# A change to a kernel

A Trainium2 kernel in raw Bass. Each change is traced through the code before it is run; then its result is given, and at the end why.

## The inputs

From the reference program:

~~~python
kernel_name = 'mk_decoder_postln_d1_seqx_r4_b1d858'
~~~

The reference program's inputs, by name, type and shape:

~~~text
x: float32 [4, 512, 512]
ctx_1024: float32 [4, 512, 256]
L0_attn_W_in: float32 [512, 2048]
L0_attn_conv_kernel: float32 [1024, 1, 4]
L0_attn_conv_bias: float32 [1024]
L0_attn_W_x: float32 [1024, 160]
L0_attn_W_dt: float32 [128, 1024]
L0_attn_b_dt: float32 [1024]
L0_attn_W_out: float32 [1024, 512]
L0_attn_A_log: float32 [1024, 16]
L0_attn_D: float32 [1024]
L0_xattn_Wq: float32 [128, 256]
L0_xattn_bq: float32 [128]
L0_xattn_Wk: float32 [128, 256]
L0_xattn_bk: float32 [128]
L0_ffn_weight: float32 [512, 512]
L0_ffn_bias: float32 [512]
~~~

## The kernel

This version passes the check below. Parts that the changes do not touch are left out, as marked.

~~~python
from contextlib import ExitStack
import concourse.bass as bass
from concourse import mybir
ALU = mybir.AluOpType
ACT = mybir.ActivationFunctionType
F32 = mybir.dt.float32
BF16 = mybir.dt.bfloat16
AX_X = mybir.AxisListType.X
P = 128
NB = 4
T = 512
H = 512
KH = H // P
E = 1024
NE = E // P
N = 16
TR = 128
KC = 4
CT = 256
NQ = 4
NJ = N // 4
NH = 2
JH = NJ // NH
UNITS = NE * NQ
TT = T // P
BANKS = 4
REPS = 4
STAGED = 1
RING = 6
TEMPS = 2
QMAX = 127.0
ROUND = 12582912.0
EPS = 1e-5
LAST = NB - 1
EARLY = 6
REST = {"wo": [2, 5, 6, 7], "q": [1], "k": [3], "en": [8, 9, 11, 12], "at": [10, 11, 13, 14],
        "xt": [13, 14, 16, 18], "av": [15, 17, 19, 21], "qt": [18, 20, 22, 24], "ff": [19, 21, 23, 25]}
REST_BESIDE = {"q": [22], "k": [22], "en": [23, 23, 26, 27], "at": [26, 27, 28, 29], "wp": [27, 28, 29, 30]}
REST_AFTER = {"wo": [3, 4, 5, 6], "xt": [5, 6, 7, 8], "av": [6, 7, 8, 9], "qt": [9, 10, 11, 12],
              "ff": [10, 11, 12, 13]}
HID_AT = [9, 10, 13, 14, 17, 18, 21, 22]
CONV_AT = [10, 11, 14, 15, 18, 19, 22, 23]
DT_AT = 25
BC_AT = 26
Z_AT = 2
GATE_AT = 3
SUM_AT = 0
FINISH_AT = 1
AHEAD = 4
NORM_LAG = 1
QUANT_LAG = 2
CTX_AT_LAST = 10
W_OUT_AT_LAST = 23
def items(b, g):
    keys = []
    after = b + 1 < NB
    n = NE * b + g // 4
    table = REST_AFTER if b == NB else REST
    def rest(kb, table, kinds):
        for kind in kinds:
            keys.extend((kind, kb, i) for i, at in enumerate(table.get(kind, ())) if at == g)
    if b >= 1:
        rest(b - 1, table, ("wo", "q", "k", "at", "en"))
    if (g % 4 == Z_AT and 0 <= n + 2 < NB * NE and n != -1) or (b, g) == (-1, 28):
        keys.append(("z", (n + 2) // NE, (n + 2) % NE))
    if after and b >= 0:
        keys.extend(("c", b + 1, i) for i, at in enumerate(CONV_AT) if at == g)
    if after:
        keys.extend(("h", b + 1, i) for i, at in enumerate(HID_AT) if at == g)
    if b >= 1:
        rest(b - 1, table, ("xt", "av", "qt", "ff"))
    if b == LAST:
        rest(b, REST_BESIDE, ("q", "k", "at", "en", "wp"))
    if after and g == DT_AT:
        keys.append(("dt", b + 1, 0))
    if after and g == BC_AT:
        keys.append(("bc", b + 1, 0))
    if after and b >= 0 and g == BC_AT + 1:
        keys.append(("bs", b + 1, 0))
    if g % 4 == GATE_AT and 0 <= n < NB * NE:
        keys.append(("g", n // NE, n % NE))
    if b == -1 and g in (28, 29):
        keys += [("w", 0, 2 * (g - 28)), ("w", 0, 2 * (g - 28) + 1)]
    if b == -1 and g == 30:
        keys.append(("ws", 0, 0))
    if g % 4 == SUM_AT and 0 <= n - 1 < NB * NE:
        keys.append(("y", (n - 1) // NE, (n - 1) % NE))
    return keys
STEPS = [(b, g) for b in range(-1, NB + 1) for g in range(UNITS)]
def norm_order():
    return [key for b, g in STEPS for key in items(b, g) if key[0] in ("wo", "av", "ff")]
def decoder_layer(nc, x, xT, ctxT, w_in, w_conv, conv_k, conv_b, w_x, w_dt, b_dt, w_out, a_log, d_skip,
# ... lines 93 to 98 left out
    norm_keys = norm_order()
    norm = {key: n for n, key in enumerate(norm_keys)}
    bc_dram = nc.dram_tensor("bc_rows", [NB, 2 * N, T], F32).ap()
    with ExitStack() as ctx:
        def sb(name, shape, dt=F32):
            return ctx.enter_context(nc.sbuf_tensor(name, shape, dt))
        def sem(name):
            return ctx.enter_context(nc.semaphore(name))
# ... lines 107 to 109 left out
        ident = sb("ident", [P, P])
# ... lines 111 to 113 left out
        cb = sb("cb", [P, NE])
        bdt = sb("bdt", [P, NE])
        Dsk = sb("Dsk", [P, NE])
        bqk = sb("bqk", [P, 2])
        ones = sb("ones", [P, 1])
        neghalf = sb("neghalf", [P, 1])
        unround = sb("unround", [P, 1])
        rounder = sb("rounder", [P, 1])
        Ddiag = sb("Ddiag", [P, NE, P])
# ... lines 123 to 126 left out
        hs = sb("hs", [P, 2, NE, T])
        steps = sb("steps", [P, 3, 2, T])
# ... lines 129 to 138 left out
        Wout = wide[:]
        x1T = wide[:, 0:KH, :]
# ... lines 141 to 152 left out
        rows_of = [x1[:]] * LAST + [hs_spare[:, KH:2 * KH, :]]
        attT_of = [attT] * LAST + [hs_spare[:, 0:KH, :]]
# ... lines 155 to 162 left out
        squares = sb("squares", [P, H], BF16)
        rowsum = sb("rowsum", [P, 4])
        rowsq = sb("rowsq", [P, 4])
        eps = sb("eps", [P, 1])
        var = sb("var", [P, 4])
        rstd = sb("rstd", [P, 4])
        nmean = sb("nmean", [P, 4])
        nmax = sb("nmax", [P, 2])
        esum = sb("esum", [P, 2])
# ... lines 172 to 174 left out
        dBu = ctx.enter_context(nc.psum_tensor("dBu", [P, NJ, 512], F32))
        G = [ctx.enter_context(nc.psum_tensor(f"dense{i}", [P, 512], F32)) for i in range(BANKS)]
# ... lines 177 to 184 left out
        s_xr = sem("x_loaded")
        s_ctx = sem("ctx_loaded")
        s_bias = sem("ffn_bias_loaded")
        s_maskset = sem("maskset")
        s_masks = sem("masks")
# ... lines 190 to 196 left out
        s_hs = sem("hs_ready")
# ... lines 198 to 200 left out
        s_bb = sem("b_spread")
        s_cc = sem("c_spread")
        s_dt = sem("steps_ready")
        s_du = sem("step_inputs_ready")
        s_gate = sem("gate_ready")
        s_rep = [sem(f"rep_loaded{i}") for i in range(REPS)]
        s_dA = sem("dA_ready")
        s_mul = sem("dBu_done")
        s_scan = sem("scan_done")
        s_p = sem("cs_done")
        s_dd = sem("d_on_diagonal")
        s_y = sem("y_ready")
        s_mx = sem("score_max")
        s_ex = sem("score_exp")
        s_rs = sem("score_sum_inverted")
        s_xi = sem("row_scale_inverted")
        s_att = sem("att_ready")
        s_sum = sem("row_sum_ready")
        s_mean = sem("mean_ready")
        s_sq = sem("row_squares_summed")
        s_var = sem("variance_ready")
        s_rstd = sem("rstd_ready")
        s_ln1 = sem("ln1_done")
        s_ln2 = sem("ln2_done")
# ... lines 225 to 229 left out
        def bank(key):
            if key[0] in ("dt", "bc") and key[1] == 0:
                return dBu[:, ("dt", "bc").index(key[0]), :]
            return G[turn[key][0]][:]
        def product_done(eng, key):
            slot, n = turn[key]
            eng.wait_ge(s_full[slot], n + 1)
        def product_read(eng, key):
            slot, n = turn[key]
            eng.wait_ge(s_free[slot], n + 1)
        def spread_at(eng, u, loaded, c, buffer):
            b, k = u // UNITS, u % UNITS
            if b and k < STAGED:
                if k == 0:
                    eng.wait_ge(s_st, 16 * 8 * b)
                return stage[c]
            if k == (STAGED if b else 0):
                eng.wait_ge(loaded, 16 * 4 * (b + 1))
            return buffer
        def normalized(eng, key):
            kind, b, i = key
            eng.wait_ge({"wo": s_ln1, "av": s_ln2, "ff": s_ln3}[kind], TT * b + i + 1)
        block = ctx.enter_context(nc.Block())
        @block.sync
        def _(sp):
            def load_w(n):
                if n >= len(wuse):
                    return
                if n >= 3:
                    product_done(sp, wuse[n - 3])
                kind, _, i = wuse[n]
                src = w_conv[i] if kind == "c" else w_in[i + (NE if kind == "g" else 0)]
                sp.dma_start(Win[:, n % 3], src).then_inc(s_win[n % 3], 16)
            def load_xT(b):
                if b >= 2:
                    product_done(sp, ("g", b - 2, NE - 1))
                sp.dma_start(xTs[:, b % 2], xT[b].rearrange("(k p) t -> p k t", p=P)).then_inc(s_xT, 16)
            def load_wx(b):
                if b:
                    product_done(sp, ("av", b - 2, TT - 1) if b >= 2 else ("ws", 0, 0))
                sp.dma_start(Wx, w_x.rearrange("(e p) n -> p e n", p=P)).then_inc(s_wx, 16)
            def load_w_out():
                sp.dma_start(wide[:], w_out.rearrange("(e p) n -> p e n", p=P)).then_inc(s_wout, 16)
            def load_bc(b, c, dst, done):
                sp.wait_ge(s_bcw, 16 * (b + 1))
                rows = bc_dram[b].rearrange("(c j n) t -> c n j t", c=2, n=4)
                for n in range(4):
                    sp.dma_start(dst[32 * n:32 * n + 32, :, :],
                                 rows[c, n:n + 1].to_broadcast([32, NJ, T])).then_inc(done, 16)
            def repeat(u):
                n, q = u // NQ, u % NQ
                sp.wait_ge(s_du, n + 1)
                if u >= REPS:
                    sp.wait_ge(s_dA, NJ * (u - REPS + 1))
                    sp.wait_ge(s_mul, NH * (u - REPS + 1))
                for c in range(4):
                    sp.dma_start(rep[32 * c:32 * c + 32, u % REPS],
                                 steps[32 * q:32 * q + 32, n % 3]).then_inc(s_rep[u % REPS], 16)
            load_w(0)
            load_xT(0)
# ... lines 290 to 296 left out
            for b, g in STEPS:
# ... lines 298 to 312 left out
                    sp.wait_ge(s_bc, b + 2)
                    sp.dma_start(bc_dram[b + 1], bc_s[0:2 * N, :]).then_inc(s_bcw, 16)
                ff_at = (REST_AFTER if b == NB else REST)["ff"]
                if b >= 1 and g - NORM_LAG - 1 in ff_at:
                    i = ff_at.index(g - NORM_LAG - 1)
                    sp.wait_ge(s_ln3, TT * (b - 1) + i + 1)
                    sp.dma_start(out[b - 1, i * P:(i + 1) * P, :], rows_of[b - 1][:, i, :]).then_inc(s_out, 16)
                if b >= 1 and g == STAGED - 1 and b <= LAST:
                    sp.wait_ge(s_mul, NH * (UNITS * b + STAGED))
# ... lines 322 to 344 left out
                if b + 1 < NB and g == UNITS - 1:
                    for c, dst in enumerate((Bb, Cb)):
# ... lines 347 to 349 left out
                        if b < 0 and c == 0:
                            for first in range(REPS):
                                repeat(first)
            sp.wait_ge(s_out, 16 * TT * NB)
        @block.gpsimd
        def _(pool):
            for dst in (ident, sel):
                nc.gpsimd.memset(dst[:], 0.0).then_inc(s_maskset, 1)
            nc.gpsimd.memset(ones[:], 1.0).then_inc(s_masks, 1)
            nc.gpsimd.memset(unround[:], -ROUND).then_inc(s_masks, 1)
            nc.gpsimd.memset(rounder[:], ROUND).then_inc(s_masks, 1)
            nc.gpsimd.memset(eps[:], EPS).then_inc(s_masks, 1)
            nc.gpsimd.memset(neghalf[:], -0.5).then_inc(s_maskset, 1)
            pool.wait_ge(s_maskset, 3)
            nc.gpsimd.affine_select(out=ident[:], in_=ident[:], compare_op=ALU.not_equal, fill=1.0,
                                    base=0, pattern=[[-1, P]], channel_multiplier=1).then_inc(s_masks, 1)
            for n, d in enumerate(range(-3, 4)):
                if n:
                    pool.wait_ge(s_masks, 5 + n)
                nc.gpsimd.affine_select(out=sel[:], in_=sel[:], compare_op=ALU.not_equal, fill=1.0,
                                        base=32 * d, pattern=[[-1, P]], channel_multiplier=1).then_inc(s_masks, 1)
            def weigh_states(u, h):
                C = spread_at(pool, u, s_cc, 1, Cb)
                pool.wait_ge(s_scan, NH * u + h + 1)
                if h and u + 1 < NB * UNITS:
                    pool.wait_ge(s_mul, NH * (u + 2))
                j = slice(JH * h, JH * h + JH)
                s = st[:, u % RING, j, :]
                nc.gpsimd.tensor_tensor(s, s, C[:, j, :], ALU.mult).then_inc(s_p, 1)
            rows = []
            for b, g in STEPS:
                u = UNITS * b + g + 1
                scanned = 0 <= u < NB * UNITS
                if scanned:
                    weigh_states(u, 0)
                for key in rows:
                    n = norm[key]
                    c = slice(n % 4, n % 4 + 1)
                    pool.wait_ge(s_var, n + 1)
                    nc.gpsimd.tensor_tensor(rstd[:, c], var[:, c], neghalf[:], ALU.pow).then_inc(s_rstd, 1)
                    pool.wait_ge(s_rstd, 2 * n + 1)
                    nc.gpsimd.tensor_tensor(nmean[:, c], nmean[:, c], rstd[:, c], ALU.mult).then_inc(s_rstd, 1)
                rows = []
                for key in items(b, g):
                    kind, kb, i = key
                    n = NE * kb + i
                    if kind == "z":
                        pool.wait_ge(s_dt, n + 1)
                        pool.wait_ge(s_hs, n + 1)
                        nc.gpsimd.tensor_tensor(steps[:, n % 3, 1, :], steps[:, n % 3, 0, :], hs[:, kb % 2, i, :],
                                                ALU.mult).then_inc(s_du, 1)
                    elif kind == "qt":
                        pool.wait_ge(s_xq, TT * kb + i + 1)
                        pool.wait_ge(s_bias, 16 * min(kb + 1, LAST))
                        x_i = rows_of[kb][:, i, :]
                        nc.gpsimd.tensor_tensor(x_i, x_i, bias_bc, ALU.add).then_inc(s_xb, 1)
                    if key in norm:
                        rows.append(key)
                if scanned:
                    weigh_states(u, 1)
        NMASKS = 4 + 1 + 7
        @block.scalar
        def _(act):
            act.dma_start(Aneg[:], a_log).then_inc(s_act_c, 16)
            act.dma_start(bdt[:], b_dt).then_inc(s_act_c, 16)
            act.dma_start(Dsk[:], d_skip).then_inc(s_act_c, 16)
            act.dma_start(bqk[:, 0:1], bq).then_inc(s_act_c, 16)
            act.dma_start(bqk[:, 1:2], bk).then_inc(s_act_c, 16)
            act.wait_ge(s_act_c, 80)
            nc.scalar.activation(Aneg[:], Aneg[:], ACT.Exp).then_inc(s_ae, 1)
            def full(key):
                product_done(act, key)
                return bank(key), s_free[turn[key][0]]
            def temp_slot(key):
                m = temp[key]
                if m >= TEMPS:
                    kind, b, i = temp_keys[m - TEMPS]
                    if kind == "g":
                        act.wait_ge(s_y, NE * b + i + 1)
                    else:
                        act.wait_ge(s_hs, i + 1)
                return ta[:, m % TEMPS, :]
            def hid_front(b, i):
                ps, _ = full(("h", b, i))
                a = temp_slot(("h", b, i))
                if i == 0:
                    act.wait_ge(s_conv_c, 32)
                nc.scalar.activation(a, ps, ACT.Identity, scale=ck[:, i, KC - 1:KC],
                                     bias=cb[:, i:i + 1]).then_inc(s_c0, 1)
            def hid_back(b, i):
                m = temp[("h", b, i)] % TEMPS
                act.wait_ge(s_conv, NE * b + i + 1)
                nc.scalar.activation(hs[:, b % 2, i, :], ta[:, m, :], ACT.Silu).then_inc(s_hs, 1)
            def projected(b, i):
                n = NE * (b - 1) + i
                ps, free = full(("h", b, i))
                if n:
                    product_done(act, ("c", (n - 1) // NE + 1, (n - 1) % NE))
                nc.scalar.copy(pj[:], ps).then_inc(free, 1)
            def convolved(b, i):
                ps, free = full(("c", b, i))
                nc.scalar.activation(hs[:, b % 2, i, :], ps, ACT.Silu, bias=cb[:, i:i + 1]).then_inc(s_hs, 1)
                act.wait_ge(s_hs, NE * b + i + 1)
                act.sem_inc(free, 1)
            def soft(b, e):
                n = NE * b + e
                ps, free = full(("z", b, e))
                if n >= 3:
                    act.wait_ge(s_dA, NJ * NQ * (n - 2))
                    act.wait_ge(s_du, n - 2)
                nc.scalar.activation(steps[:, n % 3, 0, :], ps, ACT.Softplus, bias=bdt[:, e:e + 1]).then_inc(s_dt, 1)
                act.wait_ge(s_dt, n + 1)
                act.sem_inc(free, 1)
            def exps(u, j):
                if j == 0:
                    act.wait_ge(s_rep[u % REPS], 64 * (u // REPS + 1))
                    if u < 2:
                        act.wait_ge(s_prep, 1)
                if u >= 2:
                    act.wait_ge(s_scan, NH * (u - 2) + j // JH + 1)
                nc.scalar.activation(dA[:, u % 2, j, 1:T], rep[:, u % REPS, 0, 1:T], ACT.Exp,
                                     scale=Aneg[:, u % UNITS, j:j + 1]).then_inc(s_dA, 1)
            def copied(key, dst, view):
                ps, free = full(key)
                nc.scalar.copy(dst, view(ps)).then_inc(free, 1)
            def wide_rows(ps):
                return ps.rearrange("p (k t) -> p k t", k=KH)
            def integers(key, dst):
                ps, free = full(key)
                nc.scalar.activation(dst, wide_rows(ps), ACT.Identity, bias=unround[:, 0:1]).then_inc(free, 1)
            def moments(key):
                n = norm[key]
                c = slice(n % 4, n % 4 + 1)
                act.wait_ge(s_sum, n + 1)
                nc.scalar.activation(nmean[:, c], rowsum[:, c], ACT.Identity, scale=-1 / H).then_inc(s_mean, 1)
                act.wait_ge(s_mean, n + 1)
                if n:
                    act.wait_ge(s_sq, n)
                nc.scalar.activation(squares[:], rows_of[key[1]][:, key[2], :], ACT.Square, bias=nmean[:, c],
                                     accum_out=rowsq[:, c]).then_inc(s_sq, 1)
                act.wait_ge(s_sq, n + 1)
                nc.scalar.activation(var[:, c], rowsq[:, c], ACT.Identity, scale=1 / H,
                                     bias=eps[:, 0:1]).then_inc(s_var, 1)
            def normalize(key):
                n = norm[key]
                x_i = rows_of[key[1]][:, key[2], :]
                act.wait_ge(s_rstd, 2 * n + 2)
                nc.scalar.activation(x_i, x_i, ACT.Identity, scale=rstd[:, n % 4:n % 4 + 1],
                                     bias=nmean[:, n % 4:n % 4 + 1]
                                     ).then_inc({"wo": s_ln1, "av": s_ln2, "ff": s_ln3}[key[0]], 1)
            def weigh(b, i):
                act.wait_ge(s_rs, TT * b + i + 1)
                a = att_of[b][:, i % 2, :]
                nc.scalar.activation(a, a, ACT.Identity, scale=rsum[:, i % 2:i % 2 + 1]).then_inc(s_att, 1)
            def quantize(b, i):
                act.wait_ge(s_xi, TT * b + i + 1)
                if i >= 2:
                    product_done(act, ("qt", b, i - 2))
                nc.scalar.activation(xq[:, i % 2, :], rows_of[b][:, i, :], ACT.Identity, scale=xinv[:, i:i + 1],
                                     bias=rounder[:, 0:1]).then_inc(s_xq, 1)
            act.wait_ge(s_masks, NMASKS)
            for e in range(NE):
# ... lines 512 to 515 left out
            for s, (b, g) in enumerate(STEPS):
# ... lines 517 to 529 left out
                        quantize(*key[1:])
                for kind, kb, i in items(b, g):
                    key = (kind, kb, i)
                    if key in norm:
                        norms.setdefault(s + NORM_LAG, []).append(("moments", key))
                        ends.setdefault(s + NORM_LAG, []).append(key)
                    if kind == "av":
                        norms.setdefault(s + QUANT_LAG, []).append(("quantize", key))
                    if kind == "en":
# ... lines 539 to 547 left out
                        soft(kb, i)
                    elif kind == "g":
                        ps, free = full(key)
                        nc.scalar.activation(temp_slot(key), ps, ACT.Silu).then_inc(s_gate, 1)
                        act.wait_ge(s_gate, NE * kb + i + 1)
                        act.sem_inc(free, 1)
                    elif kind == "w":
                        integers(key, WfT[:, :, i * P:(i + 1) * P])
                    elif kind == "ws":
# ... lines 557 to 566 left out
                    elif kind in "qk":
                        n = "qk".index(kind)
                        ps, free = full(key)
                        nc.scalar.activation(qk_of[kb][n], ps, ACT.Identity, bias=bqk[:, n:n + 1]).then_inc(free, 1)
                    elif kind == "en":
                        act.wait_ge(s_mx, TT * kb + i + 1)
                        if i >= 2:
                            product_done(act, ("at", kb, i - 2))
                        ps, free = full(key)
                        nc.scalar.activation(att_of[kb][:, i % 2, :], ps, ACT.Exp, bias=nmax[:, i % 2:i % 2 + 1],
                                             accum_out=esum[:, i % 2:i % 2 + 1]).then_inc(s_ex, 1)
                        act.wait_ge(s_ex, TT * kb + i + 1)
                        act.sem_inc(free, 1)
                    elif kind == "at":
                        copied(key, attT_of[kb][:, :, i * P:(i + 1) * P], wide_rows)
                    elif kind == "xt":
# ... lines 583 to 588 left out
        def _(dve):
            V = nc.vector
            chain = [0]
            def link(ins):
                chain[0] += 1
                ins.then_inc(s_chain, 1)
                dve.wait_ge(s_chain, chain[0])
            def full(key):
                product_done(dve, key)
                return bank(key), s_free[turn[key][0]]
            def rounded(dst, src, inverse):
                return V.tensor_scalar(dst, src, inverse, ROUND, ALU.mult, ALU.add)
            def add_rows(key, x_i, ps):
                n = norm[key]
                if n >= 4:
                    normalized(dve, norm_keys[n - 4])
                V.scalar_tensor_tensor(x_i, ps, 1.0, x_i, ALU.mult, ALU.add,
                                       accum_out=rowsum[:, n % 4:n % 4 + 1]).then_inc(s_sum, 1)
                dve.wait_ge(s_sum, n + 1)
            def hid_front(b, i):
                ps, free = full(("h", b, i))
                c = ta[:, temp[("h", b, i)] % TEMPS, :]
                dve.wait_ge(s_c0, NE * b + i + 1)
                for k in range(1, KC):
                    link(V.scalar_tensor_tensor(c[:, k:T], ps[:, 0:T - k], ck[:, i, KC - 1 - k:KC - k],
                                                c[:, k:T], ALU.mult, ALU.add))
                dve.sem_inc(s_conv, 1)
                dve.sem_inc(free, 1)
            def finish(b, e):
                ps, free = full(("y", b, e))
                dve.wait_ge(s_gate, NE * b + e + 1)
                V.tensor_tensor(hs[:, b % 2, e, :], ps, ta[:, temp[("g", b, e)] % TEMPS, :],
                                ALU.mult).then_inc(s_y, 1)
                dve.wait_ge(s_y, NE * b + e + 1)
                dve.sem_inc(free, 1)
            def unit(u):
                dve.wait_ge(s_rep[u % REPS], 64 * (u // REPS + 1))
                B = spread_at(dve, u, s_bb, 0, Bb)
                if u >= RING:
                    n = (u - RING) // NQ
                    product_done(dve, ("y", n // NE, n % NE))
                for h in range(NH):
                    j = slice(JH * h, JH * h + JH)
                    if u:
                        dve.wait_ge(s_scan, NH * (u - 1) + h + 1)
                    V.tensor_tensor(dBu[:, j, :], rep[:, u % REPS, 1:2, :].to_broadcast([P, JH, T]), B[:, j, :],
                                    ALU.mult).then_inc(s_mul, 1)
                for h in range(NH):
                    j = slice(JH * h, JH * h + JH)
                    dve.wait_ge(s_mul, NH * u + h + 1)
                    dve.wait_ge(s_dA, NJ * u + JH * (h + 1))
                    V.tensor_tensor_scan(st[:, u % RING, j, :].rearrange("p j t -> p (j t)"),
                                         dA[:, u % 2, j, :].rearrange("p j t -> p (j t)"),
                                         dBu[:, j, :].rearrange("p j t -> p (j t)"), 0.0,
                                         ALU.mult, ALU.add).then_inc(s_scan, 1)
# ... lines 644 to 662 left out
            dve.wait_ge(s_ae, 1)
            V.tensor_scalar(Aneg[:], Aneg[:], -1.0, None, ALU.mult).then_inc(s_prep, 1)
            norms = {}
            for s, (b, g) in enumerate(STEPS):
# ... lines 667 to 672 left out
                    finish(n // NE, n % NE)
                for kind, kb, i in norms.pop(s, []):
                    key = (kind, kb, i)
                    x_i = rows_of[kb][:, i, :] if kind in ("wp", "wo", "av", "ff") else None
                    if kind == "en":
                        dve.wait_ge(s_ex, TT * kb + i + 1)
                        if i >= 2:
                            dve.wait_ge(s_att, TT * kb + i - 1)
                        V.reciprocal(rsum[:, i % 2:i % 2 + 1], esum[:, i % 2:i % 2 + 1]).then_inc(s_rs, 1)
                    else:
                        normalized(dve, key)
                        sc = xsc[:, i:i + 1]
                        link(V.tensor_reduce(sc, x_i, AX_X, ALU.max, apply_absolute_value=True))
                        link(V.tensor_scalar(sc, sc, 1 / QMAX, 1e-12, ALU.mult, ALU.max))
                        if kb:
                            dve.wait_ge(s_xq, TT * (kb - 1) + i + 1)
                        V.reciprocal(xinv[:, i:i + 1], sc).then_inc(s_xi, 1)
                for kind, kb, i in items(b, g):
                    key = (kind, kb, i)
                    x_i = rows_of[kb][:, i, :] if kind in ("wp", "wo", "av", "ff") else None
                    if kind == "h" and kb == 0:
                        hid_front(kb, i)
                    elif kind == "en":
                        ps, _ = full(key)
                        if i >= 2:
                            dve.wait_ge(s_ex, TT * kb + i - 1)
                        V.tensor_reduce(nmax[:, i % 2:i % 2 + 1], ps, AX_X, ALU.max, negate=True).then_inc(s_mx, 1)
                        norms.setdefault(s + 1, []).append(key)
                    elif kind in ("wp", "wo", "av"):
                        if kind in ("wp", "wo") and i == 0:
                            dve.wait_ge(s_xr, 16 * (kb + 1))
                        ps, free = full(key)
                        if kind == "wp":
                            link(V.tensor_tensor(x_i, ps, x_i, ALU.add))
                        else:
                            add_rows(key, x_i, ps)
                        dve.sem_inc(free, 1)
                        if kind == "av":
                            norms.setdefault(s + QUANT_LAG, []).append(key)
                    elif kind == "ff":
                        ps, free = full(key)
                        if kb == 0 and i == 0:
                            product_read(dve, ("ws", 0, 0))
                        link(V.scalar_tensor_tensor(ps, ps, xsc[:, i:i + 1], ws_bc[:], ALU.mult, ALU.mult))
                        dve.wait_ge(s_xb, TT * kb + i + 1)
                        add_rows(key, x_i, ps)
                        dve.sem_inc(free, 1)
        @block.tensor
        def _(pe):
            def bank_of(key):
                slot, n = turn[key]
                if n:
                    pe.wait_ge(s_free[slot], n)
                return bank(key), s_full[slot]
            def product(key, pairs, rows=P):
                ps, done = bank_of(key)
                for n, (lhsT, rhs) in enumerate(pairs):
                    mm = nc.tensor.matmul(ps[0:rows, :], lhsT, rhs, start=n == 0, stop=n == len(pairs) - 1)
                mm.then_inc(done, 1)
            def first_x_product(e):
                if e == 0:
                    pe.wait_ge(s_wx, 16)
                pe.wait_ge(s_hs, e + 1)
                for key, n0, rows in ((("dt", 0, 0), 0, TR), (("bc", 0, 0), TR, 2 * N)):
                    ps, done = bank_of(key) if e == NE - 1 else (bank(key), None)
                    mm = nc.tensor.matmul(ps[0:rows, :], Wx[:, e, n0:n0 + rows], hs[:, 0, e, :],
                                          start=e == 0, stop=e == NE - 1)
                    if e == NE - 1:
                        mm.then_inc(done, 1)
            def turned(key, src):
                ps, done = bank_of(key)
                for k in range(KH):
                    mm = nc.tensor.transpose(ps[:, k * P:(k + 1) * P], src[:, k * P:(k + 1) * P], ident[:])
                mm.then_inc(done, 1)
# ... lines 747 to 760 left out
            for b, g in STEPS:
                for kind, kb, i in items(b, g):
# ... lines 763 to 785 left out
                        pass
                    elif kind == "dt":
                        pe.wait_ge(s_wx, 16 * (kb + 1))
                        pe.wait_ge(s_hs, NE * (kb + 1))
                        product(key, [(Wx[:, e, 0:TR], hs[:, kb % 2, e, :]) for e in range(NE)])
                    elif kind == "bc":
                        ps, done = bank_of(key)
# ... lines 793 to 808 left out
                    elif kind == "ws":
                        pe.wait_ge(s_wq, KH + 1)
                        ps, done = bank_of(key)
                        for k in range(KH):
# ... lines 813 to 815 left out
                    elif kind in ("wp", "wo"):
                        first = EARLY if kb == LAST and kind == "wo" else 0
                        end = EARLY if kind == "wp" else NE
                        if i == 0:
                            pe.wait_ge(s_wout, 16 * (kb + 1))
                            pe.wait_ge(s_y, NE * kb + end)
                        product(key, [(hs[:, kb % 2, e, cols], Wout[:, e, :]) for e in range(first, end)])
                    elif kind in "qk":
                        pe.wait_ge(s_ctx, 48 * (kb + 1))
                        product(key, [(Wqk_of[kb][:, "qk".index(kind), k, :], cT_of[kb][:, k, :]) for k in range(CT // P)])
                    elif kind == "en":
# ... lines 827 to 830 left out
                    elif kind == "at":
                        pe.wait_ge(s_att, TT * kb + i + 1)
                        turned(key, att_of[kb][:, i % 2, :])
                    elif kind == "xt":
                        pe.wait_ge(s_ln1, TT * kb + i + 1)
                        turned(key, rows_of[kb][:, i, :])
                    elif kind == "av":
                        product_read(pe, ("xt", kb, i))
                        if i == 0:
                            product_read(pe, ("at", kb, TT - 1))
                        product(key, [(x1T[:, k, cols], attT_of[kb][:, k, :]) for k in range(KH)])
                    elif kind == "qt":
                        pe.wait_ge(s_xq, TT * kb + i + 1)
                        turned(key, xq[:, i % 2, :])
                    elif kind == "y":
# ... lines 846 to 849 left out
_OUT = ((4, 512, 512), "float32")
def kernel(**inputs):
# ... lines 852 to 855 left out
    def columns(v):
        return v.reshape(-1, P).T
# ... lines 858 to 883 left out
    aps = [nc.dram_tensor(k, v.shape, mybir.dt.from_np(v.dtype), kind="ExternalInput").ap()
           for k, v in arrays.items()]
    out = nc.dram_tensor("out", _OUT[0], F32, kind="ExternalOutput").ap()
# ... lines 887 to 890 left out
~~~

## The check

Each version is built for the chip and then run in the instruction-level simulator with its race detector on. The run must end, and the outputs must be finite and agree with the reference within bounds. A version can fail by a data race, a semaphore race, a deadlock, NaN or inf, wrong values, a read of memory that it has not written, or a refusal by the build. The simulator fills memory that was never written with NaN and refuses most reads of bytes that still belong to an earlier tile. The race detector takes semaphore waits and drains, with what follows from them, as order. Queue order serves between TensorE's matmuls and transposes, except in the row-tile case below; on another engine it does not order a compute instruction's write after an earlier compute instruction's read, whatever the distance. It also counts as data races, when nothing orders them, two engines on one PSUM bank and 32-partition quadrant, reads included; two matmuls from different row tiles of one tiling mode into one bank and quadrant; and two Pool instructions in which different Q7 cores both read or both write the same 16 partitions, the cores being counted from each operand's start partition. A wait on an engine's compute instruction covers its earlier compute instructions. Most reads of SBUF or PSUM bytes last written under another tensor's name are refused, padding included.

## Change 1, to the kernel above

~~~diff
--- before.py
+++ after.py
@@ -115,8 +115,6 @@
         bdt = sb("bdt", [P, NE])
         Dsk = sb("Dsk", [P, NE])
         bqk = sb("bqk", [P, 2])
-        ones = sb("ones", [P, 1])
-        neghalf = sb("neghalf", [P, 1])
         unround = sb("unround", [P, 1])
         rounder = sb("rounder", [P, 1])
         Ddiag = sb("Ddiag", [P, NE, P])
@@ -163,8 +161,7 @@
         squares = sb("squares", [P, H], BF16)
         rowsum = sb("rowsum", [P, 4])
         rowsq = sb("rowsq", [P, 4])
-        eps = sb("eps", [P, 1])
-        var = sb("var", [P, 4])
+        scaled = sb("scaled", [P, 4])
         rstd = sb("rstd", [P, 4])
         nmean = sb("nmean", [P, 4])
         nmax = sb("nmax", [P, 2])
@@ -201,24 +198,20 @@
         s_bb = sem("b_spread")
         s_cc = sem("c_spread")
         s_dt = sem("steps_ready")
-        s_du = sem("step_inputs_ready")
-        s_gate = sem("gate_ready")
         s_rep = [sem(f"rep_loaded{i}") for i in range(REPS)]
         s_dA = sem("dA_ready")
         s_mul = sem("dBu_done")
         s_scan = sem("scan_done")
         s_p = sem("cs_done")
         s_dd = sem("d_on_diagonal")
-        s_y = sem("y_ready")
         s_mx = sem("score_max")
-        s_ex = sem("score_exp")
         s_rs = sem("score_sum_inverted")
         s_xi = sem("row_scale_inverted")
         s_att = sem("att_ready")
-        s_sum = sem("row_sum_ready")
+        s_raw = sem("rows_and_sum_ready")
         s_mean = sem("mean_ready")
+        s_cent = sem("row_offset_ready")
         s_sq = sem("row_squares_summed")
-        s_var = sem("variance_ready")
         s_rstd = sem("rstd_ready")
         s_ln1 = sem("ln1_done")
         s_ln2 = sem("ln2_done")
@@ -237,6 +230,11 @@
         def product_read(eng, key):
             slot, n = turn[key]
             eng.wait_ge(s_free[slot], n + 1)
+        def hidden_ready(eng, b, e):
+            if b:
+                product_read(eng, ("c", b, e))
+            else:
+                eng.wait_ge(s_hs, e + 1)
         def spread_at(eng, u, loaded, c, buffer):
             b, k = u // UNITS, u % UNITS
             if b and k < STAGED:
@@ -278,7 +276,7 @@
                                  rows[c, n:n + 1].to_broadcast([32, NJ, T])).then_inc(done, 16)
             def repeat(u):
                 n, q = u // NQ, u % NQ
-                sp.wait_ge(s_du, n + 1)
+                product_read(sp, ("z", n // NE, n % NE))
                 if u >= REPS:
                     sp.wait_ge(s_dA, NJ * (u - REPS + 1))
                     sp.wait_ge(s_mul, NH * (u - REPS + 1))
@@ -313,8 +311,8 @@
                     sp.wait_ge(s_bc, b + 2)
                     sp.dma_start(bc_dram[b + 1], bc_s[0:2 * N, :]).then_inc(s_bcw, 16)
                 ff_at = (REST_AFTER if b == NB else REST)["ff"]
-                if b >= 1 and g - NORM_LAG - 1 in ff_at:
-                    i = ff_at.index(g - NORM_LAG - 1)
+                if b >= 1 and g - NORM_LAG - 2 in ff_at:
+                    i = ff_at.index(g - NORM_LAG - 2)
                     sp.wait_ge(s_ln3, TT * (b - 1) + i + 1)
                     sp.dma_start(out[b - 1, i * P:(i + 1) * P, :], rows_of[b - 1][:, i, :]).then_inc(s_out, 16)
                 if b >= 1 and g == STAGED - 1 and b <= LAST:
@@ -355,17 +353,14 @@
         def _(pool):
             for dst in (ident, sel):
                 nc.gpsimd.memset(dst[:], 0.0).then_inc(s_maskset, 1)
-            nc.gpsimd.memset(ones[:], 1.0).then_inc(s_masks, 1)
             nc.gpsimd.memset(unround[:], -ROUND).then_inc(s_masks, 1)
             nc.gpsimd.memset(rounder[:], ROUND).then_inc(s_masks, 1)
-            nc.gpsimd.memset(eps[:], EPS).then_inc(s_masks, 1)
-            nc.gpsimd.memset(neghalf[:], -0.5).then_inc(s_maskset, 1)
-            pool.wait_ge(s_maskset, 3)
+            pool.wait_ge(s_maskset, 2)
             nc.gpsimd.affine_select(out=ident[:], in_=ident[:], compare_op=ALU.not_equal, fill=1.0,
                                     base=0, pattern=[[-1, P]], channel_multiplier=1).then_inc(s_masks, 1)
             for n, d in enumerate(range(-3, 4)):
                 if n:
-                    pool.wait_ge(s_masks, 5 + n)
+                    pool.wait_ge(s_masks, 3 + n)
                 nc.gpsimd.affine_select(out=sel[:], in_=sel[:], compare_op=ALU.not_equal, fill=1.0,
                                         base=32 * d, pattern=[[-1, P]], channel_multiplier=1).then_inc(s_masks, 1)
             def weigh_states(u, h):
@@ -376,38 +371,29 @@
                 j = slice(JH * h, JH * h + JH)
                 s = st[:, u % RING, j, :]
                 nc.gpsimd.tensor_tensor(s, s, C[:, j, :], ALU.mult).then_inc(s_p, 1)
-            rows = []
-            for b, g in STEPS:
+            rows = {}
+            for s, (b, g) in enumerate(STEPS):
                 u = UNITS * b + g + 1
                 scanned = 0 <= u < NB * UNITS
                 if scanned:
                     weigh_states(u, 0)
-                for key in rows:
+                for key in rows.pop(s, []):
                     n = norm[key]
                     c = slice(n % 4, n % 4 + 1)
-                    pool.wait_ge(s_var, n + 1)
-                    nc.gpsimd.tensor_tensor(rstd[:, c], var[:, c], neghalf[:], ALU.pow).then_inc(s_rstd, 1)
-                    pool.wait_ge(s_rstd, 2 * n + 1)
-                    nc.gpsimd.tensor_tensor(nmean[:, c], nmean[:, c], rstd[:, c], ALU.mult).then_inc(s_rstd, 1)
-                rows = []
+                    pool.wait_ge(s_sq, n + 1)
+                    nc.gpsimd.tensor_scalar(rstd[:, c], rowsq[:, c], EPS, -0.5, ALU.add, ALU.pow).then_inc(s_rstd, 1)
                 for key in items(b, g):
                     kind, kb, i = key
-                    n = NE * kb + i
-                    if kind == "z":
-                        pool.wait_ge(s_dt, n + 1)
-                        pool.wait_ge(s_hs, n + 1)
-                        nc.gpsimd.tensor_tensor(steps[:, n % 3, 1, :], steps[:, n % 3, 0, :], hs[:, kb % 2, i, :],
-                                                ALU.mult).then_inc(s_du, 1)
-                    elif kind == "qt":
+                    if kind == "qt":
                         pool.wait_ge(s_xq, TT * kb + i + 1)
                         pool.wait_ge(s_bias, 16 * min(kb + 1, LAST))
                         x_i = rows_of[kb][:, i, :]
                         nc.gpsimd.tensor_tensor(x_i, x_i, bias_bc, ALU.add).then_inc(s_xb, 1)
                     if key in norm:
-                        rows.append(key)
+                        rows.setdefault(s + NORM_LAG + (kind == "ff"), []).append(key)
                 if scanned:
                     weigh_states(u, 1)
-        NMASKS = 4 + 1 + 7
+        NMASKS = 2 + 1 + 7
         @block.scalar
         def _(act):
             act.dma_start(Aneg[:], a_log).then_inc(s_act_c, 16)
@@ -425,7 +411,7 @@
                 if m >= TEMPS:
                     kind, b, i = temp_keys[m - TEMPS]
                     if kind == "g":
-                        act.wait_ge(s_y, NE * b + i + 1)
+                        product_read(act, ("y", b, i))
                     else:
                         act.wait_ge(s_hs, i + 1)
                 return ta[:, m % TEMPS, :]
@@ -448,18 +434,16 @@
                 nc.scalar.copy(pj[:], ps).then_inc(free, 1)
             def convolved(b, i):
                 ps, free = full(("c", b, i))
-                nc.scalar.activation(hs[:, b % 2, i, :], ps, ACT.Silu, bias=cb[:, i:i + 1]).then_inc(s_hs, 1)
-                act.wait_ge(s_hs, NE * b + i + 1)
-                act.sem_inc(free, 1)
+                nc.scalar.activation(hs[:, b % 2, i, :], ps, ACT.Silu, bias=cb[:, i:i + 1]).then_inc(free, 1)
             def soft(b, e):
                 n = NE * b + e
                 ps, free = full(("z", b, e))
                 if n >= 3:
                     act.wait_ge(s_dA, NJ * NQ * (n - 2))
-                    act.wait_ge(s_du, n - 2)
+                    product_read(act, ("z", (n - 3) // NE, (n - 3) % NE))
                 nc.scalar.activation(steps[:, n % 3, 0, :], ps, ACT.Softplus, bias=bdt[:, e:e + 1]).then_inc(s_dt, 1)
-                act.wait_ge(s_dt, n + 1)
-                act.sem_inc(free, 1)
+                act.wait_ge(s_dt, 2 * n + 1)
+                nc.scalar.activation(ps, ps, ACT.Softplus, bias=bdt[:, e:e + 1]).then_inc(s_dt, 1)
             def exps(u, j):
                 if j == 0:
                     act.wait_ge(s_rep[u % REPS], 64 * (u // REPS + 1))
@@ -480,20 +464,31 @@
             def moments(key):
                 n = norm[key]
                 c = slice(n % 4, n % 4 + 1)
-                act.wait_ge(s_sum, n + 1)
+                if key[0] == "ff":
+                    product_read(act, key)
                 nc.scalar.activation(nmean[:, c], rowsum[:, c], ACT.Identity, scale=-1 / H).then_inc(s_mean, 1)
-                act.wait_ge(s_mean, n + 1)
+                nc.scalar.activation(scaled[:, c], rowsum[:, c], ACT.Identity, scale=-H ** -1.5).then_inc(s_mean, 1)
+                act.wait_ge(s_mean, 2 * n + 2)
                 if n:
                     act.wait_ge(s_sq, n)
-                nc.scalar.activation(squares[:], rows_of[key[1]][:, key[2], :], ACT.Square, bias=nmean[:, c],
-                                     accum_out=rowsq[:, c]).then_inc(s_sq, 1)
-                act.wait_ge(s_sq, n + 1)
-                nc.scalar.activation(var[:, c], rowsq[:, c], ACT.Identity, scale=1 / H,
-                                     bias=eps[:, 0:1]).then_inc(s_var, 1)
+                nc.scalar.activation(squares[:], rows_of[key[1]][:, key[2], :], ACT.Square, scale=H ** -0.5,
+                                     bias=scaled[:, c], accum_out=rowsq[:, c]).then_inc(s_sq, 1)
+            def summed(key):
+                n = norm[key]
+                if n >= 4:
+                    normalized(act, norm_keys[n - 4])
+                ps, free = full(key)
+                nc.scalar.activation(rows_of[key[1]][:, key[2], :], ps, ACT.Identity,
+                                     accum_out=rowsum[:, n % 4:n % 4 + 1]).then_inc(s_raw, 1)
+                act.wait_ge(s_raw, sum(k[0] != "ff" for k in norm_keys[:n + 1]))
+                act.sem_inc(free, 1)
             def normalize(key):
                 n = norm[key]
                 x_i = rows_of[key[1]][:, key[2], :]
-                act.wait_ge(s_rstd, 2 * n + 2)
+                c = slice(n % 4, n % 4 + 1)
+                act.wait_ge(s_rstd, n + 1)
+                nc.scalar.activation(nmean[:, c], nmean[:, c], ACT.Identity, scale=rstd[:, c]).then_inc(s_cent, 1)
+                act.wait_ge(s_cent, n + 1)
                 nc.scalar.activation(x_i, x_i, ACT.Identity, scale=rstd[:, n % 4:n % 4 + 1],
                                      bias=nmean[:, n % 4:n % 4 + 1]
                                      ).then_inc({"wo": s_ln1, "av": s_ln2, "ff": s_ln3}[key[0]], 1)
@@ -530,8 +525,14 @@
                         quantize(*key[1:])
                 for kind, kb, i in items(b, g):
                     key = (kind, kb, i)
-                    if key in norm:
+                    if kind == "wp":
+                        copied(key, rows_of[kb][:, i, :], lambda ps: ps)
+                    elif kind == "ff":
                         norms.setdefault(s + NORM_LAG, []).append(("moments", key))
+                        ends.setdefault(s + NORM_LAG + 1, []).append(key)
+                    elif kind in ("wo", "av"):
+                        summed(key)
+                        moments(key)
                         ends.setdefault(s + NORM_LAG, []).append(key)
                     if kind == "av":
                         norms.setdefault(s + QUANT_LAG, []).append(("quantize", key))
@@ -548,9 +549,7 @@
                         soft(kb, i)
                     elif kind == "g":
                         ps, free = full(key)
-                        nc.scalar.activation(temp_slot(key), ps, ACT.Silu).then_inc(s_gate, 1)
-                        act.wait_ge(s_gate, NE * kb + i + 1)
-                        act.sem_inc(free, 1)
+                        nc.scalar.activation(temp_slot(key), ps, ACT.Silu).then_inc(free, 1)
                     elif kind == "w":
                         integers(key, WfT[:, :, i * P:(i + 1) * P])
                     elif kind == "ws":
@@ -574,9 +573,7 @@
                             product_done(act, ("at", kb, i - 2))
                         ps, free = full(key)
                         nc.scalar.activation(att_of[kb][:, i % 2, :], ps, ACT.Exp, bias=nmax[:, i % 2:i % 2 + 1],
-                                             accum_out=esum[:, i % 2:i % 2 + 1]).then_inc(s_ex, 1)
-                        act.wait_ge(s_ex, TT * kb + i + 1)
-                        act.sem_inc(free, 1)
+                                             accum_out=esum[:, i % 2:i % 2 + 1]).then_inc(free, 1)
                     elif kind == "at":
                         copied(key, attT_of[kb][:, :, i * P:(i + 1) * P], wide_rows)
                     elif kind == "xt":
@@ -598,13 +595,12 @@
                 return bank(key), s_free[turn[key][0]]
             def rounded(dst, src, inverse):
                 return V.tensor_scalar(dst, src, inverse, ROUND, ALU.mult, ALU.add)
-            def add_rows(key, x_i, ps):
+            def add_rows(key, x_i, ps, free):
                 n = norm[key]
                 if n >= 4:
                     normalized(dve, norm_keys[n - 4])
                 V.scalar_tensor_tensor(x_i, ps, 1.0, x_i, ALU.mult, ALU.add,
-                                       accum_out=rowsum[:, n % 4:n % 4 + 1]).then_inc(s_sum, 1)
-                dve.wait_ge(s_sum, n + 1)
+                                       accum_out=rowsum[:, n % 4:n % 4 + 1]).then_inc(free, 1)
             def hid_front(b, i):
                 ps, free = full(("h", b, i))
                 c = ta[:, temp[("h", b, i)] % TEMPS, :]
@@ -616,11 +612,9 @@
                 dve.sem_inc(free, 1)
             def finish(b, e):
                 ps, free = full(("y", b, e))
-                dve.wait_ge(s_gate, NE * b + e + 1)
+                product_read(dve, ("g", b, e))
                 V.tensor_tensor(hs[:, b % 2, e, :], ps, ta[:, temp[("g", b, e)] % TEMPS, :],
-                                ALU.mult).then_inc(s_y, 1)
-                dve.wait_ge(s_y, NE * b + e + 1)
-                dve.sem_inc(free, 1)
+                                ALU.mult).then_inc(free, 1)
             def unit(u):
                 dve.wait_ge(s_rep[u % REPS], 64 * (u // REPS + 1))
                 B = spread_at(dve, u, s_bb, 0, Bb)
@@ -673,12 +667,22 @@
                     finish(n // NE, n % NE)
                 for kind, kb, i in norms.pop(s, []):
                     key = (kind, kb, i)
-                    x_i = rows_of[kb][:, i, :] if kind in ("wp", "wo", "av", "ff") else None
+                    x_i = rows_of[kb][:, i, :] if kind == "av" else None
                     if kind == "en":
-                        dve.wait_ge(s_ex, TT * kb + i + 1)
+                        product_read(dve, key)
                         if i >= 2:
                             dve.wait_ge(s_att, TT * kb + i - 1)
                         V.reciprocal(rsum[:, i % 2:i % 2 + 1], esum[:, i % 2:i % 2 + 1]).then_inc(s_rs, 1)
+                    elif kind == "z":
+                        ps, free = full(key)
+                        n = NE * kb + i
+                        dve.wait_ge(s_dt, 2 * n + 2)
+                        hidden_ready(dve, kb, i)
+                        if n >= 3:
+                            for c in range(NQ):
+                                u = NQ * (n - 3) + c
+                                dve.wait_ge(s_rep[u % REPS], 64 * (u // REPS + 1))
+                        V.tensor_tensor(steps[:, n % 3, 1, :], ps, hs[:, kb % 2, i, :], ALU.mult).then_inc(free, 1)
                     else:
                         normalized(dve, key)
                         sc = xsc[:, i:i + 1]
@@ -689,34 +693,26 @@
                         V.reciprocal(xinv[:, i:i + 1], sc).then_inc(s_xi, 1)
                 for kind, kb, i in items(b, g):
                     key = (kind, kb, i)
-                    x_i = rows_of[kb][:, i, :] if kind in ("wp", "wo", "av", "ff") else None
+                    x_i = rows_of[kb][:, i, :] if kind == "ff" else None
+                    if kind == "z":
+                        norms.setdefault(s + 1, []).append(key)
                     if kind == "h" and kb == 0:
                         hid_front(kb, i)
                     elif kind == "en":
                         ps, _ = full(key)
                         if i >= 2:
-                            dve.wait_ge(s_ex, TT * kb + i - 1)
+                            product_read(dve, ("en", kb, i - 2))
                         V.tensor_reduce(nmax[:, i % 2:i % 2 + 1], ps, AX_X, ALU.max, negate=True).then_inc(s_mx, 1)
                         norms.setdefault(s + 1, []).append(key)
-                    elif kind in ("wp", "wo", "av"):
-                        if kind in ("wp", "wo") and i == 0:
-                            dve.wait_ge(s_xr, 16 * (kb + 1))
-                        ps, free = full(key)
-                        if kind == "wp":
-                            link(V.tensor_tensor(x_i, ps, x_i, ALU.add))
-                        else:
-                            add_rows(key, x_i, ps)
-                        dve.sem_inc(free, 1)
-                        if kind == "av":
-                            norms.setdefault(s + QUANT_LAG, []).append(key)
+                    elif kind == "av":
+                        norms.setdefault(s + QUANT_LAG, []).append(key)
                     elif kind == "ff":
                         ps, free = full(key)
                         if kb == 0 and i == 0:
                             product_read(dve, ("ws", 0, 0))
                         link(V.scalar_tensor_tensor(ps, ps, xsc[:, i:i + 1], ws_bc[:], ALU.mult, ALU.mult))
                         dve.wait_ge(s_xb, TT * kb + i + 1)
-                        add_rows(key, x_i, ps)
-                        dve.sem_inc(free, 1)
+                        add_rows(key, x_i, ps, free)
         @block.tensor
         def _(pe):
             def bank_of(key):
@@ -786,7 +782,8 @@
                         pass
                     elif kind == "dt":
                         pe.wait_ge(s_wx, 16 * (kb + 1))
-                        pe.wait_ge(s_hs, NE * (kb + 1))
+                        for e in range(NE):
+                            hidden_ready(pe, kb, e)
                         product(key, [(Wx[:, e, 0:TR], hs[:, kb % 2, e, :]) for e in range(NE)])
                     elif kind == "bc":
                         ps, done = bank_of(key)
@@ -818,8 +815,13 @@
                         end = EARLY if kind == "wp" else NE
                         if i == 0:
                             pe.wait_ge(s_wout, 16 * (kb + 1))
-                            pe.wait_ge(s_y, NE * kb + end)
-                        product(key, [(hs[:, kb % 2, e, cols], Wout[:, e, :]) for e in range(first, end)])
+                            pe.wait_ge(s_xr, 16 * (kb + 1))
+                            for e in range(first, end):
+                                product_read(pe, ("y", kb, e))
+                        if first:
+                            product_read(pe, ("wp", kb, i))
+                        product(key, [(ident[:], rows_of[kb][:, i, :])]
+                                + [(hs[:, kb % 2, e, cols], Wout[:, e, :]) for e in range(first, end)])
                     elif kind in "qk":
                         pe.wait_ge(s_ctx, 48 * (kb + 1))
                         product(key, [(Wqk_of[kb][:, "qk".index(kind), k, :], cT_of[kb][:, k, :]) for k in range(CT // P)])
@@ -838,7 +840,8 @@
                         product_read(pe, ("xt", kb, i))
                         if i == 0:
                             product_read(pe, ("at", kb, TT - 1))
-                        product(key, [(x1T[:, k, cols], attT_of[kb][:, k, :]) for k in range(KH)])
+                        product(key, [(ident[:], rows_of[kb][:, i, :])]
+                                + [(x1T[:, k, cols], attT_of[kb][:, k, :]) for k in range(KH)])
                     elif kind == "qt":
                         pe.wait_ge(s_xq, TT * kb + i + 1)
                         turned(key, xq[:, i % 2, :])
~~~

### Trace

1. The diff in order.
 - Tiles: `ones`, `neghalf`, `eps`, `var` go; `scaled` [P,4] comes.
 - Semaphores: `s_du`, `s_gate`, `s_y`, `s_ex`, `s_sum`, `s_var` go; `s_raw`, `s_cent` come.
 - `hidden_ready`: `s_free` of "c", or `s_hs` for batch 0.
 - SP: `repeat` waits on z's `s_free`; the output store moves one step later.
 - Pool: fewer memsets, new mask counts, one `tensor_scalar` per norm, z product gone.
 - ACT: `convolved`, `soft`, gate and "en" free their banks directly; new `summed`; `moments` and `normalize` rewritten; "wp" copied.
 - DVE: z product one step later; `add_rows` only for "ff".
 - PE: `ident` x rows opens the wp, wo and av groups; new waits.

2. Masks. `s_masks` gets unround 1, rounder 2, ident 3, then sel 4 to 10. The wait for n=1 is 3+1=4, after the first sel select; n=6 waits 9. `NMASKS` = 2+1+7 = 10. `s_maskset` gets two memsets and the wait is 2. Counts agree. Space shrinks by [P,1] and [P,4] tiles.

3. z on ACT. The first Softplus reads `ps` and writes `steps[:, n % 3, 0, :]`, making `s_dt` 2n+1; ACT waits for it, then rewrites `ps` in place from the untouched product, making 2n+2. n=0: 1, 2; n=31: 63, 64. The in-place write is fp32, a 4-byte PSUM write as the Trainium skill's PSUM page demands.

4. z on DVE. It waits `s_dt` 2n+2, so both ACT writes have landed, and then `hidden_ready`. One operand is PSUM and one SBUF, legal for VectorE. Does the write to `steps[..,1]` overtake DMA reads of n-3? Four waits at `64 * (u // REPS + 1)`: n=3 gives u=0..3 and 64 each; n=31 gives u=112..115 and 64*29. The next repeat in a slot waits on `s_dA` of the unit before, whose exps waited for that full count, so increments do not mix. `soft` overwrites row 0 after `s_dA` 16(n-2), whose exps also waited for the DMA. `repeat` waits on the DVE increment, which implies both rows are written.

5. `finish` overwrites `hs`, which DVE's z product read. DVE queue order would not serve. It waits for y's product, which follows the scans, hence `s_rep`, hence `repeat`, hence z's `s_free`. Ordered.

6. `s_free` as a data signal. PE waits `s_free[slot] >= n` before use n, so value n+1 can come only from that key's reader. The gate activation writes `ta` and increments; "en" writes `att` and `esum` and increments; y writes `hs` and increments. All are attached to the producing instruction, the completion signal that the Trainium skill (PSUM — Partial Sum Buffer) requires. `convolved` no longer raises `s_hs`; the printed users with batch above 0 are moved to `hidden_ready`. The lines of "bc" and "y" are partly left out.

7. Sums on PE. The wo group is `ident` times `rows_of[kb]`, then hs times Wout; start only on the first, stop on the last. PE waits `s_xr` 16(kb+1) at i=0. For the last batch wp covers e=0..5 plus x, `copied` puts it in rows, and wo waits `product_read(pe, ("wp", kb, i))` then adds rows and e=6,7. No term is counted twice. For av, rows were normalized before xt, which PE waited for through `s_ln1`. ACT overwrites rows after `full(key)`, so after PE's read.

8. `summed` and `moments`. `s_raw` counts non-ff keys up to n and ACT issues those in norm order, so the wait is exact. The two mean writes give `s_mean` 2n+2. Square of x*H^-0.5 - sum*H^-1.5, summed, equals the variance; Pool's (rowsq + EPS)^-0.5 is rstd. `nmean * rstd` follows under `s_cent` n+1. The signs agree with x*rstd - mean*rstd.

9. Reuse of four columns. `summed` waits for normalization of n-4; for ff DVE waits for it and ACT then waits on ff's free. `scaled` of n-4 was read by a Square covered by the `s_sq` wait in moments(n-3). `rowsq` of n-4 was read by Pool before `s_rstd`, hence before that normalization. Could ACT wait on its own later normalize? wo at 3,4,5,6 and av at 6: av0's n-4 is wo0, finished at the end of step 4. ff3 at 25 has n-4 = ff0 of 19, finished at 21. No self-wait.

10. Pool order against `s_rstd` n+1. av2 and ff0 both fall at 19: Pool does av2 at 20 and ff0 at 21. av3 and ff1 at 21: 22 and 23. An ff at s and an av at s+1 meet at s+2 with ff inserted first. The order stays the norm order. The normalize for ff is at the end of s+2, the step of Pool's rstd. The last store trigger is 25+3=28, inside 32 steps.

11. z's bank is now held until DVE's next step. Can PE stall for good? If banks turn round robin (the `turn` lines are left out), the fourth product after z needs its bank. At g=10 it is en2 at step 11, and DVE frees z before its items there. At g=14 it is c at 15. At g=18 for b=1,2 the products after z are c, h, xt3, qt0, so qt0 in the same step needs z freed at DVE's step 19. The ACT branch for qt is left out; if ACT waits there, DVE must get through its step-19 unit without ACT's step-19 exps. The two dA buffers and `AHEAD = 4` = NJ fit exps one unit ahead, but the placing lines are left out. This stays an unproven risk.

12. "en": `nmax` of i-2 is free after `product_read(dve, ("en", kb, i - 2))`; `esum` of i-2 was read before `s_rs`, on which ACT waited in `weigh`. With both i=0 and 1 at 23 the columns differ. Gate slots: `temp_slot` waits on y's free, raised by the DVE instruction that reads `ta`. Closed.

13. Weighing. Every printed data order closes, the arithmetic agrees, and counts match. The riskiest new access is DVE's write of `steps[:, n % 3, 1, :]` over bytes that DMAs read, closed by the four `s_rep` waits. The remaining doubt is a hang around z's longer bank tenure at g=18, resting on unseen lines. The forecast is a pass.

Verdict before the run: it passes the check (chance of passing: 72 in 100).

### Result

The version was refused by the build.

~~~text
AssertionError: tensor_scalar on nc.gpsimd: op0=add and op1=pow must each be one of bypass, add, subtract, mult, max, min, is_equal, is_gt, is_ge, is_le, is_lt, the Pool engine's TENSOR_SCALAR op set (neuron-cc: NCC_IXCG966 "Instruction engine check failed (Pool)"; a bit-vector op pair is a Vector-engine-only form there, NCC_IBIR766). not_equal and the bit-vector ops run on nc.vector.tensor_scalar; divide, pow, mod and abs_max on neither engine's tensor_scalar
  line 890, in kernel: decoder_layer(nc, *aps, out)
  line 352, in decoder_layer: @block.gpsimd
  line 384, in _: nc.gpsimd.tensor_scalar(rstd[:, c], rowsq[:, c], EPS, -0.5, ALU.add, ALU.pow).then_inc(s_rstd, 1)
~~~

## Trying a fix

The message refuses `nc.gpsimd.tensor_scalar` with op0=add and op1=pow: pow is outside the Pool set it lists, and it allows pow on neither engine's `tensor_scalar`. The change set this off by folding the EPS add and the -0.5 power into one instruction, at the call that traceback line 384 quotes. The version before used `tensor_tensor` with `ALU.pow` against `neghalf`, which built. Step 8 checked the arithmetic and not the opcode. A repair must supply (rowsq + EPS)^-0.5 in legal forms: a `tensor_scalar` add, which is in the set, then the `tensor_tensor` power, with a wait between. That is two `s_rstd` increments per key, so `normalize` needs 2n+2. `neghalf` and its memset return, so `s_maskset` reaches 3. No other printed Pool `tensor_scalar` exists.

~~~diff
--- before.py
+++ after.py
@@ -116,4 +116,5 @@
         Dsk = sb("Dsk", [P, NE])
         bqk = sb("bqk", [P, 2])
+        neghalf = sb("neghalf", [P, 1])
         unround = sb("unround", [P, 1])
         rounder = sb("rounder", [P, 1])
@@ -356,5 +357,6 @@
             nc.gpsimd.memset(unround[:], -ROUND).then_inc(s_masks, 1)
             nc.gpsimd.memset(rounder[:], ROUND).then_inc(s_masks, 1)
-            pool.wait_ge(s_maskset, 2)
+            nc.gpsimd.memset(neghalf[:], -0.5).then_inc(s_maskset, 1)
+            pool.wait_ge(s_maskset, 3)
             nc.gpsimd.affine_select(out=ident[:], in_=ident[:], compare_op=ALU.not_equal, fill=1.0,
                                     base=0, pattern=[[-1, P]], channel_multiplier=1).then_inc(s_masks, 1)
@@ -382,5 +384,7 @@
                     c = slice(n % 4, n % 4 + 1)
                     pool.wait_ge(s_sq, n + 1)
-                    nc.gpsimd.tensor_scalar(rstd[:, c], rowsq[:, c], EPS, -0.5, ALU.add, ALU.pow).then_inc(s_rstd, 1)
+                    nc.gpsimd.tensor_scalar(rstd[:, c], rowsq[:, c], EPS, None, ALU.add).then_inc(s_rstd, 1)
+                    pool.wait_ge(s_rstd, 2 * n + 1)
+                    nc.gpsimd.tensor_tensor(rstd[:, c], rstd[:, c], neghalf[:], ALU.pow).then_inc(s_rstd, 1)
                 for key in items(b, g):
                     kind, kb, i = key
@@ -487,5 +491,5 @@
                 x_i = rows_of[key[1]][:, key[2], :]
                 c = slice(n % 4, n % 4 + 1)
-                act.wait_ge(s_rstd, n + 1)
+                act.wait_ge(s_rstd, 2 * n + 2)
                 nc.scalar.activation(nmean[:, c], nmean[:, c], ACT.Identity, scale=rstd[:, c]).then_inc(s_cent, 1)
                 act.wait_ge(s_cent, n + 1)
~~~

Both Pool forms are legal, and the wait orders the power after the add. Key n makes `s_rstd` 2n+1 and 2n+2, the count that `normalize` now awaits. The old reader of the `rstd` column is ordered before the Square that Pool awaits. `NMASKS` stays 10, and one [P, 1] tile fits in the space the change freed. The refusal came before the Tensor block was built, so a removed name in left-out lines or the z bank hang may still show. Chance of passing: 66 in 100.

The patched version deadlocked.

~~~text
DeadlockException: Deadlock detected!
simulate(): machine quiescent with 23 timeline(s) still parked — deadlock:
  core 0 I-1626: parked on SemWait { wait: SyncWait { sync_type: semaphore, id: 140, ant_name: Some("dBu_done"), wait_mode: sem_ge_imm, wait_value: Some(108), wait_reg: None }, receive_overhead_ns: 35 }
  core 0 I-1628: parked on DeviceAcquire { device: Engine { engine: Pool, component: WAIT_STAGE }, role: OTHER, parts: DeviceParts { mask: 65535, mode: 0 } }
  core 0 I-1630: parked on DeviceAcquire { device: Engine { engine: Pool, component: WAIT_STAGE }, role: OTHER, parts: DeviceParts { mask: 65535, mode: 0 } }
  core 0 I-1632: parked on DeviceAcquire { device: Engine { engine: Pool, component: WAIT_STAGE }, role: OTHER, parts: DeviceParts { mask: 65535, mode: 0 } }
[cut]
~~~

### A second try, on top of the first

The first fault is gone; a deadlock it hid shows. `dBu_done` 108 is NH*(u+2) with u=52: Pool at b=1, g=19, past its wait for unit 52's scan and short of unit 53's multiply. The Pool `DeviceAcquire` rows queue behind it; other rows are cut. Vector's step-19 `norms` list is av1 (entered at 17), then z (entered at 18). The av1 entry waits `s_ln2`, from ACT's step-18 normalize, likely after ACT's step-18 items. Those include qt0, four products after z (c, h, xt3, qt0), so likely on z's bank, which Vector frees only after av1: a cycle. The change's later z product set it off; step 11 suspected qt0 but missed av1. Taking z first breaks the cycle for every such step.

~~~diff
--- before.py
+++ after.py
@@ -670,5 +670,5 @@
                 if g % 4 == FINISH_AT and 0 <= n < NB * NE:
                     finish(n // NE, n % NE)
-                for kind, kb, i in norms.pop(s, []):
+                for kind, kb, i in sorted(norms.pop(s, []), key=lambda entry: entry[0] != "z"):
                     key = (kind, kb, i)
                     x_i = rows_of[kb][:, i, :] if kind == "av" else None
~~~

The z product needs only ACT's `soft`, an earlier item than qt0 in step 18, and older hidden rows and copies. It then frees the bank, PE turns qt0, ACT ends step 18 and av1 follows. The sort is stable and z and av share no tile, so no count changes. The same walk over steps 10, 14 and 22 finds no cycle. The bank order and ACT's placing rest on left-out lines, and later faults may remain. Chance of passing: 72 in 100.

The patched version passed the check.

The patched version passed, though it was not run on a chip. The reorder alone followed the deadlocked run, so the run confirms that freeing z before the av entry lets the kernel finish. The exact cycle stays unproven, since bank turns and ACT's placing were guessed at left-out lines. The patch cures the hang with no added wait. It keeps the change, except that the first try's edit splits the fused Pool power in two.

## Why change 1 failed

Two rules decide the case. The build's message gives the first: each op of a Pool `tensor_scalar` must be in that form's own list. Before the change, the power was a Pool `tensor_tensor` on a tile of exponents, a form that the build took. The refusal comes while `@block.gpsimd` is built, so no wait, value or address matters to it.

The second rule is about progress, and the deadlocked run bears it out. An engine that holds a PSUM bank must not wait, before it frees the bank, for work that stands behind that bank's next product.

Before the change, ACT freed z's bank in `soft`, inside the item itself, so no entry of Vector's `norms` list stood between z and its release. The change moved the release into that list without putting it first. The runs fit the likely cycle: the same program with z taken first ends and agrees with the reference.

On a chip. The build refuses this version, so no program exists and nothing reaches a chip.

The trace in hindsight. Step 8 went wrong. It treated the Pool line as arithmetic only: "Pool's (rowsq + EPS)^-0.5 is rstd." The formula is right, but whether Pool's `tensor_scalar` takes `ALU.pow` was never asked. Steps 3 and 4 did test the new ScalarE and VectorE operands for legality; the new Pool instruction form got no such test.

The diff gave the clue. It replaced a `tensor_tensor` pow, fed by a tile `neghalf` that was filled with -0.5 for it, by an immediate -0.5 in another instruction. Passing code that spends a tile and a memset on a constant hints that the immediate form may not be available.

Step 11 came close to the second fault. It named qt0 at g=18 and Vector's step 19, but looked for the danger in the exps of that step. It did not list what precedes z in `norms.pop(s, [])`: the av entry was put there two steps ahead, z only one, so av stood first.

Step 1 also misread `soft`: it listed `soft` among the functions that free their banks directly, but `soft` now raises only `s_dt`, and DVE's z product frees that bank, as steps 4 and 11 assume. Step 2 misstated space. `scaled` replaces `var` at the same [P, 4], so the net loss is three [P, 1] tiles.

To carry over. When a change moves an op such as pow from a Pool `tensor_tensor` into a Pool `tensor_scalar` with immediates, check op0 and op1 each against that instruction's allowed ops before checking the arithmetic or the waits. When a change moves a bank's release to another engine's later step, list every wait that the engine makes before that release, and check that none depends on the bank's next product.
